# A change to a kernel

A Trainium2 kernel in raw Bass. Each change is traced through the code before it is run; then its result is given, and at the end why.

## The inputs

From the reference program:

~~~python
kernel_name = 'mk_seq_preln_d1_jaxref_r8_167e5a'
~~~

The reference program's inputs, by name, type and shape:

~~~text
L0_attn_x: float32 [2, 1024, 128]
L0_attn_Wq: float32 [128, 128]
L0_attn_bq: float32 [128]
L0_attn_Wk: float32 [128, 128]
L0_attn_bk: float32 [128]
L0_attn_Wv: float32 [128, 128]
L0_attn_bv: float32 [128]
L0_attn_Wo: float32 [128, 128]
L0_attn_bo: float32 [128]
L0_attn_rel_emb: float32 [32, 16]
L0_ffn_router_w: float32 [8, 128]
L0_ffn_router_b: float32 [8]
L0_ffn_w1: float32 [8, 128, 512]
L0_ffn_b1: float32 [8, 512]
L0_ffn_w2: float32 [8, 512, 128]
L0_ffn_b2: float32 [8, 128]
L0_ffn_gamma: float32 [128]
L0_ffn_beta: float32 [128]
~~~

## The kernel

This version passes the check below. Parts that the changes do not touch are left out, as marked.

~~~python
from contextlib import ExitStack
import numpy as np
import concourse.bass as bass
from concourse import mybir
F32 = mybir.dt.float32
BF16 = mybir.dt.bfloat16
FP16 = mybir.dt.float16
ALU = mybir.AluOpType
ACT = mybir.ActivationFunctionType
AX = mybir.AxisListType
B, N, D, H, HD = 2, 1024, 128, 16, 8
F = 512
NBUCKET, MAXDIST = 32, 128
SCALE = float(HD) ** -0.5
EPS = 1e-5
TILES = B * N // 128
TPB = N // 128
HG = 4
GPB = H // HG
G = B * GPB
NPART = 3
ROWS = NPART * NPART * HD
KS = ROWS
MROW = ROWS
KST = MROW + 2
IC = 512
# ... lines 27 to 30 left out
BW = 384
NEARU = 240
XC = BW // 128
STEPS = [(ic, jb) for ic in range(N // IC) for jb in range(4 * (ic + 1))]
NSTEP = len(STEPS)
FIRST_STEP = {ic: STEPS.index((ic, 0)) for ic in range(N // IC)}
def step_cols(ic, jb):
    off = max(0, jb * 128 - ic * IC)
# ... lines 39 to 60 left out
SPLIT = {SPLIT0: 0, NU - 2: 1}
# ... lines 62 to 77 left out
def places():
    pts, t = [], 0.0
    for s in range(NSTEP):
        ic, jb = STEPS[(s + 1) % NSTEP]
        half = 2 * step_cols(ic, jb)[1] + (640 if near_cols(ic, jb) else 0)
        for pos, cost in enumerate((half, half, 4.2 * step_cols(*STEPS[s])[1])):
# ... lines 84 to 87 left out
    for u in range(NU):
        at = t * (S_START + (S_END - S_START) * done / sum(costs[:-1]))
        if u == NU - 1:
            at = t * M1_AT
        done += costs[u]
        s, pos = next((s, pos) for c, s, pos in pts if c > at % t)
        (own if at >= t else out).setdefault((s, pos), []).append(u)
# ... lines 95 to 103 stand in the diff
    own, out = {}, {}
    slots = [(s, pos) for s in range(FIRST_STEP[1] - 1) for pos in range(3)]
    for u in range(OWN0 + 2, NU - 1):
        own.setdefault(slots[(u - OWN0 - 2) * len(slots) // (NU - 3 - OWN0)], []).append(u)
    own[slots[-1]].append(NU - 1)
    out[slots[-1]] = list(range(FIRST0))
    slots = [(s, pos) for s in range(FIRST_STEP[1] - 1, NSTEP) for pos in range(3)]
# ... lines 111 to 132 left out
def wait_apart(eng, semaphore, value):
    if not isinstance(value, int):
        value = eng.to_reg(value)
        eng.wait_ge(semaphore, 1)
    eng.wait_ge(semaphore, value)
def build(nc, x, early, late, vectors, table, out):
    ctx = ExitStack()
    with ctx:
        def sb(name, shape, dt=F32):
            return ctx.enter_context(nc.sbuf_tensor(name, shape, dt))
        def sem(name):
            return ctx.enter_context(nc.semaphore(name))
        X = sb("X", [128, TILES, D])
        XN = sb("XN", [128, TILES, D])
        xnT = sb("xnT", [128, B, N])
# ... lines 148 to 159 stand in the diff
        NM = sb("NM", [128, 2, 16])
        MC = sb("MC", [128, 2, 4, 2, HG], BF16)
        mrow = sb("mrow", [8, 2, IC], BF16)
        junk = sb("junk", [128, NSM, HG, 256], BF16)
        eps = sb("eps", [128, 1])
        idb = sb("idb", [128, 128], BF16)
        flb = sb("flb", [128, 64 + 128], BF16)
        warm = sb("warm", [128, 1])
        tmp4 = sb("tmp4", [128, TILES])
        early_s = sb("early_s", [128, 5 * D + 64 + 8 + 2 * XC])
        wq_s, wk_s, wv_s, idf = (early_s[:, i * D:(i + 1) * D] for i in range(4))
        flp = early_s[:, 4 * D:5 * D + 64]
        cols = early_s[:, 5 * D + 64:5 * D + 72]
        mk_s = early_s[:, 5 * D + 72:5 * D + 72 + 2 * XC].rearrange("p (a c o) -> p a c o", a=2, o=1)
        late_s = sb("late_s", [128, D + 2 * F])
        wo_s, w1_s = late_s[:, 0:D], late_s[:, D:D + F]
        w2_s = late_s[:, D + F:D + 2 * F].rearrange("p (t d) -> p t d", d=D)
        rows = sb("rows", [128, 5, D])
        table_s = sb("table_s", [NBUCKET, H + 2 * BW])
        emb_s = table_s[:, 0:H]
        oh_s = table_s[:, H:H + 2 * BW].rearrange("p (a x) -> p a x", a=2)
        Ff = sb("Ff", [128, XC, H])
        F16 = sb("F16", [128, 2, XC, H], FP16)
        Fr = sb("Fr", [128, XC, H], BF16)
        st6 = sb("st6", [128, TILES, 6])
        mv = sb("mv", [128, TILES, 2])
        sd = sb("sd", [128, TILES])
        rs = sb("rs", [128, TILES])
        U = sb("U", [128, 2, IC])
        Z = sb("Z", [128, 2, IC])
        mhalf = sb("mhalf", [128, 4])
        work = QS[:, :, :, :, :].rearrange("p b q a n -> p (b q a n)").bitcast(F32)
        X1 = work[:, 4 * IC:8 * IC].rearrange("p (t d) -> p t d", d=D)
        T2 = [work[:, 8 * IC:9 * IC], work[:, 9 * IC:10 * IC]] + [
            OT[:, 0:1, c * IC:(c + 1) * IC].rearrange("p o n -> p (o n)") for c in range(2)]
        tT = work[:, 10 * IC:12 * IC].rearrange("p (c n) -> p c n", c=2)
# ... lines 196 to 201 stand in the diff
        ST = ps[:, 0:4, :].rearrange("p (b h) n -> p b h n", b=2)
        SM = ps[:, 4:4 + NSM, :]
        OV = ps[:, 7, :]
        qk_d = nc.dram_tensor("qk_scratch", (2, 2, NPART * G, HG * HD, IC), BF16, kind="Internal")
        f16_d = nc.dram_tensor("f16_scratch", (2, BW, H), FP16, kind="Internal")
        fr_d = nc.dram_tensor("fr_scratch", (BW, H), BF16, kind="Internal")
# ... lines 208 to 210 left out
        s_rows = sem("s_rows")
        s_eps = sem("s_eps")
        s_zero = sem("s_zero")
        s_cst = sem("s_cst")
        s_d0 = sem("s_d0")
        s_var = sem("s_var")
        s_sd = sem("s_sd")
        s_xn = sem("s_xn")
        s_tp = sem("s_tp")
        s_xt = sem("s_xt")
        s_q1 = sem("s_q1")
        s_q3 = [[sem(f"s_q3{b}{x}") for x in "qk"] for b in range(B)]
# ... lines 223 to 234 stand in the diff
        s_qst = [[sem(f"s_qst{b}{c}") for c in range(2)] for b in range(B)]
        s_late = sem("s_late")
# ... lines 237 to 244 stand in the diff
        s_ms = sem("s_ms")
        s_md = [sem(f"s_md{i}") for i in range(2)]
        s_str = sem("s_str")
        s_exp = sem("s_exp")
        s_pv = sem("s_pv")
# ... lines 250 to 262 left out
        e_v3 = sem("e_v3"); e_r3 = sem("e_r3")
        e_sc = sem("e_sc")
        e_u = sem("e_u")
# ... lines 266 to 294 stand in the diff
            def gather(g, c0, c1, done):
                b, hg = g // GPB, g % GPB
                num = NUM[:, b * TPB:(b + 1) * TPB, :].rearrange("p t d -> p (t d)")
                for h in range(HG):
                    r0 = 32 * hg + HD * h
                    sp.dma_start(DEN[r0:r0 + HD, b, c0:c1], OT[32 * h + HD:32 * h + 2 * HD, g, c0:c1]).then_inc(done, 16)
                for h in range(HG):
                    r0 = 32 * hg + HD * h
                    sp.dma_start(num[r0:r0 + HD, c0:c1], OT[32 * h:32 * h + HD, g, c0:c1]).then_inc(done, 16)
            sp.wait_ge(s_f, 1)
            sp.dma_start(bass.AP(fr_d, 0, [[H, 128], [128 * H, XC], [1, H]]), Fr[:, :, :]).then_inc(s_fst[0], 16)
            sp.wait_ge(s_f, 2)
# ... lines 307 to 333 stand in the diff
                sp.wait_ge(s_ov, 2 + 2 * (g + 1))
                gather(g, 0, N, s_g[g // GPB])
            def load(g, p, sums=()):
                move_m(p, 1, g)
# ... lines 338 to 341 left out
                move_m(1 - p, 0, g + 1)
                sp.wait_ge(s_str, 2 * NSTEP * g + 2 * (FIRST_STEP[1] + 4))
                load_half(g + 2, p, 0)
                for k in sums[1:]:
                    gather_all(k)
            def second_half(g, p):
                sp.wait_ge(s_str, 2 * NSTEP * (g - 1))
                load_half(g, p, 1)
            for r in range(0, G // 2 - 2):
                for p in range(2):
                    load(2 * r + p, p)
            load(G - 4, 0, sums=(0, 1))
            load(G - 3, 1, sums=(2, 3))
            move_m(0, 1, G - 2)
            second_half(G - 1, 1)
            gather_all(4)
            move_m(1, 0, G - 1)
            gather_all(5)
            move_m(1, 1, G - 1)
            gather_all(6)
            for c in range(2):
                sp.wait_ge(s_ov, 2 + 2 * (G - 1) + c + 1)
                gather(G - 1, c * IC, (c + 1) * IC, s_g[2 + c])
            ov = out.rearrange("b (t p) d -> p (b t) d", p=128)
            for c in range(4):
                sp.wait_ge(e_u, c + 1)
                sp.dma_start(ov[:, 4 * c:4 * c + 4, :],
                             U[:, c % 2, :].rearrange("p (t d) -> p t d", t=4)).then_inc(e_out[c % 2], 16)
            sp.wait_ge(e_out[0], 32)
# ... lines 371 to 429 stand in the diff
                ins.then_inc(s_p2, 1)
                pool.wait_ge(s_p2, np2[0])
            def rstd(c, dst, ready, done, n):
                pool.wait_ge(ready, n)
                v = tmp4[:, 4 * c:4 * c + 4]
                own(nc.gpsimd.tensor_scalar(v, mv[:, 4 * c:4 * c + 4, 1], EPS, None, ALU.add))
                nc.gpsimd.tensor_tensor(dst[:, 4 * c:4 * c + 4], v, mhalf[:, :], ALU.pow).then_inc(done, 1)
            def add_rows(c):
                pool.wait_ge(e_pe["t"], c + 1)
                t = T2[c].rearrange("p (t d) -> p t d", d=D)
                nc.gpsimd.tensor_tensor(t, t, rows[:, 4:5, :].broadcast_to([128, 4, D]), ALU.add).then_inc(e_tb, 1)
                x1 = X1[:, 4 * c:4 * c + 4, :]
                nc.gpsimd.tensor_tensor(x1, x1, rows[:, 3:4, :].broadcast_to([128, 4, D]), ALU.add).then_inc(e_xb, 1)
            own(nc.gpsimd.memset(tmp4[:, :], 0.0))
# ... lines 444 to 448 left out
            rstd(0, rs, e_v3, e_r3, 1)
            add_rows(2)
            rstd(1, rs, e_v3, e_r3, 2)
            rstd(3, sd, e_v2, e_r2, 4)
            add_rows(3)
            rstd(2, rs, e_v3, e_r3, 3)
            rstd(3, rs, e_v3, e_r3, 4)
        @block.scalar
        def _(act):
# ... lines 458 to 461 left out
            def turned(b, half):
                act.wait_ge(s_tp, TASK["T", b, half] + 1)
                nc.scalar.copy(xnT[:, b, half * IC:(half + 1) * IC], ps[:, BANK["T", b, half], :]).then_inc(s_xt, 1)
            def first_parts(b, c):
                for qk in range(2):
# ... lines 467 to 477 stand in the diff
                nc.scalar.copy(NBH[:, :, 32 * i:32 * i + 32],
                               ps[:, FLIP_BANK[i], :].rearrange("p (c h) -> p h c", h=H)).then_inc(s_nbh, 1)
            def deviation(k):
# ... lines 481 to 505 stand in the diff
                off, w = step_cols(*STEPS[s])
                for q in range(2):
                    act.wait_ge(s_str, 2 * NSTEP * g + 2 * s + q + 1)
                    if q == 0:
                        act.wait_ge(s_pv, NSTEP * g + s + 1)
                    nc.scalar.activation(PT[:, s % 3, 2 * q:2 * q + 2, off:off + w],
                                         ST[:, q, :, off:off + w], ACT.Exp).then_inc(s_exp, 1)
            def sums(g, ic):
                act.wait_ge(s_pv, NSTEP * g + 3 + (NSTEP if ic else FIRST_STEP[1]))
                nc.scalar.copy(OT[:, bass.ds(g, 1), ic * IC:(ic + 1) * IC].rearrange("p o n -> p (o n)"),
                               OV[:, :]).then_inc(s_ov, 1)
            def group(g, last=False):
                for s in range(NSTEP):
                    if s + 1 < NSTEP:
# ... lines 520 to 528 left out
            def task(n):
                kind, c = TASKS2[n]
                bank = ps[:, BANKS2[n], :]
                if kind == "t":
                    act.wait_ge(e_pe["t"], c + 1)
                    nc.scalar.copy(tT[:, c % 2, :], bank).then_inc(e_tTs, 1)
                elif kind[0] == "h":
                    f = int(kind[1])
                    act.wait_ge(e_pe["h"], h_count(n))
                    nc.scalar.activation(hid[c % 2][:, f * IC:(f + 1) * IC], bank, ACT.Relu,
                                         bias=cols[:, 4 + f:5 + f]).then_inc(e_hs, 1)
# ... lines 540 to 548 left out
        def _(dve):
# ... lines 550 to 554 left out
            nc.vector.memset(eps[:, :], EPS).then_inc(s_eps, 1)
            nc.vector.memset(OV[:, :], 0.0).then_inc(s_ov, 2)
# ... lines 557 to 559 left out
            def stats0(k):
# ... lines 561 to 566 left out
                last.then_inc(s_var, 1)
            def norm(k):
                dve.wait_ge(s_sd, k + 1)
                own(nc.vector.reciprocal(rs[:, 4 * k:4 * k + 4], sd[:, 4 * k:4 * k + 4]))
                for t in range(4 * k, 4 * k + 4):
                    last = nc.vector.tensor_scalar(XN[:, t, :], X[:, t, :], mv[:, t, 0:1], rs[:, t:t + 1],
                                                   ALU.subtract, ALU.mult)
                last.then_inc(s_xn, 1)
            def split(c, qk):
                k = c * 2 + qk
                dve.wait_ge(s_q1, k + 1)
                bank = ps[:, BANK["QK"[qk], 0, c], :]
                q = QS[:, 0, qk, :, c * IC:(c + 1) * IC]
                R_ = R[0][:, k, :]
                own(nc.vector.scalar_tensor_tensor(R_, bank, cols[:, qk:qk + 1], q[:, 0, :],
                                                   ALU.add, ALU.subtract))
                mid = nc.vector.tensor_copy(q[:, 1, :], R_).then_inc(s_mid, 1)
                if qk:
                    dve.wait_ge(s_mid, k + 1)
                    nc.vector.tensor_tensor(q[:, 2, :], R_, q[:, 1, :], ALU.subtract).then_inc(s_q3[0][1], 1)
            def bias_table():
                got = ps[:, BANK["F", 0, 0], 0:2 * XC * H].rearrange("p (a c h) -> p a c h", a=2, c=XC)
                mask = [mk_s[:, a, :, :].broadcast_to([128, XC, H]) for a in range(2)]
                dve.wait_ge(s_tp, TASK["F", 0, 0] + 1)
                nc.vector.scalar_tensor_tensor(Fr[:, :, :], got[:, 1, :, :], SCALE, mask[1],
                                               ALU.mult, ALU.add).then_inc(s_f, 1)
                own(nc.vector.scalar_tensor_tensor(Ff[:, :, :], got[:, 0, :, :], SCALE / BSC, mask[0],
                                                   ALU.mult, ALU.add))
# ... lines 595 to 606 stand in the diff
            bias_table()
            stats0(1)
            norm(1)
            nc.vector.tensor_copy(idb[:, :], idf[:, :]).then_inc(s_cst, 1)
            nc.vector.tensor_copy(flb[:, :], flp[:, :]).then_inc(s_cst, 1)
# ... lines 612 to 622 stand in the diff
                if u[0] == "m":
                    half = u[1]
                    nc.vector.tensor_copy(mrow[:, half, :], bank.bitcast(BF16)[0:8, 0:IC]).then_inc(s_smf, 1)
                    return
                ib, heads = u[1], u[2]
                if u[0] == "far":
                    w, piece = u[4], u[5]
                    nc.vector.tensor_reduce(FM[:, ib, heads[0]:heads[-1] + 1, piece],
                                            bank[:, 0:w * len(heads)].rearrange("p (h n) -> p h n", n=w),
# ... lines 632 to 638 stand in the diff
                                                              FM[:, ib, h, 2:3])
                    last.then_inc(s_smf, 1)
                if k in SPLIT:
                    half = SPLIT[k]
                    dve.wait_ge(s_smf, NU * g + k + NSM + 1)
                    fm = FM[:, 4 * half:4 * half + 4, :, :].rearrange("p i h q -> p (i h) q")
                    nm = NM[:, half, :]
                    m0, m1 = (MC[:, half, :, q, :] for q in range(2))
                    v = 4 * g + 2 * half
                    nc.vector.tensor_reduce(nm, fm, AX.X, ALU.max, negate=True).then_inc(s_dm, 1)
                    dve.wait_ge(s_dm, v + 1)
                    nm3 = nm.rearrange("p (i h) -> p i h", h=HG)
                    nc.vector.tensor_copy(m0, nm3).then_inc(s_dm, 1)
# ... lines 652 to 658 stand in the diff
                        i = RECIP_AFTER.index(k)
                        if i == 0:
# ... lines 661 to 671 stand in the diff
                    unit(g, p, NU - 1)
                    units(g + 1, 1 - p)
            unit(G - 2, 0, NU - 1)
            units(G - 1, 1, with_reciprocals=True)
            unit(G - 1, 1, NU - 1)
# ... lines 677 to 681 left out
            def invert(c, part, parts):
                w = IC // parts
                if c >= 2:
                    dve.wait_ge(s_g[1], 128 * (GPB - 1))
                    dve.wait_ge(s_g[c], 128)
                den = DEN[:, c // 2, (c % 2) * IC + part * w:(c % 2) * IC + (part + 1) * w]
                own2(nc.vector.reciprocal(den, den))
            def normalise(c):
# ... lines 690 to 692 left out
                nc.vector.tensor_tensor(num, num, DEN[:, c // 2, (c % 2) * IC:(c % 2 + 1) * IC],
                                        ALU.mult).then_inc(e_at, 1)
# ... lines 695 to 701 left out
            def residual(c):
                dve.wait_ge(e_pe["y"], c + 1)
                nc.vector.tensor_tensor(X1[:, 4 * c:4 * c + 4, :].rearrange("p t d -> p (t d)"),
                                        ps[:, BANKS2[TASKS2.index(("y", c))], :],
                                        X[:, 4 * c:4 * c + 4, :].rearrange("p t d -> p (t d)"), ALU.add).then_inc(e_x1, 1)
# ... lines 707 to 715 left out
            def ffn_sum(c):
# ... lines 717 to 720 left out
                nc.vector.tensor_tensor(Z[:, c % 2, :].rearrange("p (t d) -> p t d", d=D), got,
                                        T2[c].rearrange("p (t d) -> p t d", d=D),
                                        ALU.add).then_inc(e_z, 1)
# ... lines 724 to 772 left out
        def _(pe):
            def task_f():
                for k in range(2 * XC):
                    last = nc.tensor.matmul(ps[:, BANK["F", 0, 0], k * H:(k + 1) * H],
# ... lines 777 to 779 left out
            def task_t(b, half):
                pe.wait_ge(s_xn, 2 * b + half + 1)
                for i in range(4):
                    last = nc.tensor.transpose(ps[:, BANK["T", b, half], i * 128:(i + 1) * 128],
                                               XN[:, b * TPB + 4 * half + i, :], idf[:, :])
                last.then_inc(s_tp, 1)
            def task_qk(b, c, qk):
                pe.wait_ge(s_xt, 2 * b + c + 1)
                nc.tensor.matmul(ps[:, BANK["QK"[qk], b, c], :], (wq_s, wk_s)[qk][:, :],
                                 xnT[:, b, c * IC:(c + 1) * IC], start=True, stop=True).then_inc(s_tp, 1)
            def task_v(b, half):
                for i in range(4):
                    j0 = (4 * half + i) * 128
                    last = nc.tensor.matmul(ps[:, BANK["V", b, half], i * 128:(i + 1) * 128],
                                            xnT[:, b, j0:j0 + 128], wv_s[:, :], start=True, stop=True)
                last.then_inc(s_tp, 1)
            def task_qks(b, c):
# ... lines 797 to 804 stand in the diff
            task_f()
            pe.wait_ge(s_early, 16)
            task_t(0, 0)
            task_qks(0, 0)
            task_t(0, 1)
# ... lines 810 to 812 left out
            pe.wait_ge(s_f, 2)
            pe.wait_ge(s_ov, 2)
            pe.wait_ge(s_cst, 2)
# ... lines 816 to 824 stand in the diff
                pe.wait_ge(s_smf, NU * g + k + 1)
                if u[0] == "m":
                    half = u[1]
                    pe.wait_ge(s_ms, 2 * g + half + 1)
                    for i in range(4):
                        last = nc.tensor.transpose(bank.bitcast(BF16)[0:8, i * 128:(i + 1) * 128],
                                                   MC[:, half, i, :, :].rearrange("p q h -> p (q h)"), idb[:, :])
                    last.then_inc(s_smr, 1)
                    return
                ib, heads = u[1], u[2]
                if u[0] == "far":
                    j0, w = u[3], u[4]
                else:
                    j0, w = max(0, ib - 1) * 128, 128 if ib == 0 else 256
                cuts = [(j0, w)] if j0 // IC == (j0 + w - 1) // IC else [(j0, IC - j0), (IC, j0 + w - IC)]
                for i, h in enumerate(heads):
                    for j, n in cuts:
                        last = nc.tensor.matmul(bank[:, i * w + j - j0:i * w + j - j0 + n],
                                                QA[0:KS, p, ib // 4, h, (ib % 4) * 128:(ib % 4 + 1) * 128],
                                                KA[0:KS, p, j // IC, h, j % IC:j % IC + n], start=True, stop=True)
                last.then_inc(s_smr, 1)
            def scores(g, p, s, q):
                ic, jb = STEPS[s]
                off, w = step_cols(ic, jb)
                near = near_cols(ic, jb)
                if q == 0 and jb == 0:
                    pe.wait_ge(s_md[ic], 16 * g + 16)
                pe.wait_ge(s_exp, 2 * NSTEP * g + 2 * s + q + 1)
                for h in range(2 * q, 2 * q + 2):
                    last = nc.tensor.matmul(ST[:, q, h % 2, off:off + w],
                                            KA[0:KST, p, jb // 4, h, (jb % 4) * 128:(jb % 4 + 1) * 128],
                                            QA[0:KST, p, ic, h, off:off + w], start=True, stop=not near,
# ... lines 857 to 863 stand in the diff
                for q in range(2 if near else 0):
                    for h in range(2 * q, 2 * q + 2):
                        for c, u0, n in near:
# ... lines 867 to 873 stand in the diff
                ic, jb = STEPS[s]
                off, w = step_cols(ic, jb)
                if jb == 0:
# ... lines 877 to 883 stand in the diff
            def task(n):
                kind, c = TASKS2[n]
                bank = ps[:, BANKS2[n], :]
                if n == 0:
                    pe.wait_ge(s_late, 16)
                    pe.wait_ge(s_smf, NSM + NU * G)
                if BANKS2[n] >= 6 and n < len(WITHIN) + 8:
                    pe.wait_ge(s_ov, 2 + 2 * G)
# ... lines 892 to 925 left out
            def group(g, p, load, last=False, first=False):
                def s_units_at(s, pos):
                    for k in (OWN_UNITS0 if first else OWN_UNITS).get((s, pos), []):
                        unit(g, p, k)
                    if not last:
                        for k in (NEXT_UNITS0 if first else NEXT_UNITS).get((s, pos), []):
                            if k in HALF_UNITS:
                                pe.wait_ge(s_ldqk[1 - p][HALF_UNITS[k]], 96 * load)
                            unit(g + 1, 1 - p, k)
                for s in range(NSTEP):
                    if s + 1 < NSTEP:
# ... lines 937 to 943 stand in the diff
                    s_units_at(s, 0)
                    if at:
# ... lines 946 to 954 stand in the diff
                        for n in tasks_at(s):
# ... lines 956 to 966 stand in the diff
                        pe.wait_ge(s_r, 2)
                    task_v(1, V_AT[k])
                if k in HALF_UNITS:
                    pe.wait_ge(s_ldqk[0][HALF_UNITS[k]], 96)
                unit(0, 0, k)
            pe.wait_ge(s_r, 4)
            pe.wait_ge(s_vc, 4)
            nc.tensor.matmul(ps[0:64, 0, 0:64], flb[:, 0:64], flb[:, 0:64], start=True, stop=True).then_inc(s_pv, 3)
            pe.wait_ge(s_tt, 1)
            for q in range(2):
                scores(0, 0, 0, q)
                unit(0, 0, OWN0 + q)
            biases(0, 0)
            group(0, 0, 1, first=True)
            group(1, 1, 2)
            for r in range(1, G // 2 - 1):
                for p in range(2):
                    group(2 * r + p, p, r + 1 + p)
            group(G - 2, 0, G // 2)
            group(G - 1, 1, 0, last=True)
            for n in range(len(WITHIN), len(TASKS2)):
                if n == len(WITHIN):
                    pe.wait_ge(s_exp, 2 + 2 * NSTEP * G)
# ... lines 990 to 992 left out
def stage0_tasks():
    order = [("F", 0, 0)]
    for half in range(2):
        order += [("T", 0, half), ("Q", 0, half), ("K", 0, half)]
    order += [("V", 0, 0), ("V", 0, 1)]
    order += [("T", 1, 0), ("T", 1, 1), ("Q", 1, 0), ("K", 1, 0), ("Q", 1, 1), ("K", 1, 1), ("V", 1, 0), ("V", 1, 1)]
    bank = {("F", 0, 0): 6}
    bank.update({("T", 0, 0): 0, ("T", 0, 1): 1, ("Q", 0, 0): 2, ("K", 0, 0): 3, ("Q", 0, 1): 4,
                 ("K", 0, 1): 5, ("V", 0, 0): 0, ("V", 0, 1): 1,
                 ("T", 1, 0): 2, ("T", 1, 1): 3, ("Q", 1, 0): 0, ("K", 1, 0): 1, ("Q", 1, 1): 2,
# ... lines 1003 to 1009 stand in the diff
    large = exact + (np.log(np.maximum(n, 1).astype(np.float32) / np.float32(exact))
                     / np.float32(np.log(MAXDIST / exact)) * np.float32(NBUCKET - exact)).astype(np.int32)
    return np.where(n < exact, np.maximum(n, 0), np.minimum(large, NBUCKET - 1))
def _constants():
    n = np.arange(BW) - 127
    oh = np.zeros((NBUCKET, BW), np.float32)
# ... lines 1016 to 1019 left out
    m = np.arange(BW)
    nr = 255 - m
    okr = nr >= 0
    ohr = np.zeros((NBUCKET, BW), np.float32)
# ... lines 1024 to 1032 left out
def kernel(L0_attn_x, L0_attn_Wq, L0_attn_bq, L0_attn_Wk, L0_attn_bk, L0_attn_Wv, L0_attn_bv, L0_attn_Wo,
# ... lines 1034 to 1047 left out
    late = _np.concatenate([_np.asarray(L0_attn_Wo).T, _np.asarray(L0_ffn_w1)[0], w2], axis=1)
    vectors = _np.stack([_np.asarray(v) for v in (L0_attn_bv, L0_attn_bo, L0_ffn_gamma, L0_ffn_beta,
# ... lines 1050 to 1064 left out
~~~

## The check

Each version is built for the chip and then run in the instruction-level simulator with its race detector on. The run must end, and the outputs must be finite and agree with the reference within bounds. A version can fail by a data race, a semaphore race, a deadlock, NaN or inf, wrong values, a read of memory that it has not written, or a refusal by the build. The simulator fills memory that was never written with NaN and refuses most reads of bytes that still belong to an earlier tile. The race detector takes semaphore waits and drains, with what follows from them, as order. Queue order serves between TensorE's matmuls and transposes, except in the row-tile case below; on another engine it does not order a compute instruction's write after an earlier compute instruction's read, whatever the distance. It also counts as data races, when nothing orders them, two engines on one PSUM bank and 32-partition quadrant, reads included; two matmuls from different row tiles of one tiling mode into one bank and quadrant; and two Pool instructions in which different Q7 cores both read or both write the same 16 partitions, the cores being counted from each operand's start partition. A wait on an engine's compute instruction covers its earlier compute instructions. Most reads of SBUF or PSUM bytes last written under another tensor's name are refused, padding included.

## Change 1, to the kernel above

~~~diff
--- before.py
+++ after.py
@@ -95,9 +95,9 @@
     return out, own
 S_START, S_END, M1_AT = 0.15, 1.03, 1.06
 NEXT_UNITS, OWN_UNITS = places()
-QK_AT = {1: (0, 0), 3: (0, 1), 5: (1, 0), 7: (1, 1)}
-REMAINDER_AT = {4: (0, 0), 6: (0, 1), 8: (1, 0), 10: (1, 1)}
-V_AT = {9: 0, 11: 1}
+T_AT = {2: 0, 4: 1}
+QK_AT = {5: (0, 0), 6: (0, 1), 7: (1, 0), 8: (1, 1)}
+V_AT = {10: 0, 12: 1}
 RECIP_AFTER = (6, 14, 22, 30)
 OWN0 = 17
 def places0():
@@ -148,12 +148,9 @@
         QS = sb("QS", [128, B, 2, NPART, N], BF16)
         QA = sb("QA", [128, 2, 2, HG, IC], BF16)
         KA = sb("KA", [128, 2, 2, HG, IC], BF16)
-        TT = sb("TT", [128, 2, HG, NEARU], FP16)
-        TL = sb("TL", [128, NEARU, H], FP16)
-        NB = sb("NB", [128, 2, HG, 256], BF16)
+        TT = sb("TT", [128, GPB, HG, NEARU], FP16)
         NBH = sb("NBH", [128, H, 256], BF16)
-        VA = sb("VA", [128, G, TPB, HG * HD])
-        VG = sb("VG", [128, 2, TPB, HG, 2 * HD])
+        VG = sb("VG", [128, TPB, G, HG, 2 * HD])
         PT = sb("PT", [128, 3, HG, IC])
         OT = sb("OT", [128, G, N])
         FM = sb("FM", [128, TPB, HG, 3])
@@ -196,6 +193,7 @@
         hid = [work[:, 0:4 * IC],
                KA[:, 0:1, :, :, :].rearrange("p o c h n -> p (o c h n)").bitcast(F32)]
         R = [PT[:, 1, :, :], OT[:, 4:6, :].rearrange("p g (c n) -> p (g c) n", n=IC)]
+        TL = OT[:, 6:8, :].rearrange("p g n -> p (g n)").bitcast(FP16)[:, 0:NEARU * H]
         rev = PT[:, 0, :, :].rearrange("p h n -> p (h n)").bitcast(BF16)
         NUM, DEN = XN, xnT
         ps = ctx.enter_context(nc.psum_tensor("ps", [128, 8, 512], F32))
@@ -223,12 +221,14 @@
         s_mid = sem("s_mid")
         s_r = sem("s_r")
         s_p0 = sem("s_p0")
+        s_p1 = sem("s_p1")
         s_vc = sem("s_vc")
         s_v = sem("s_v")
         s_f = sem("s_f")
         s_fst = [sem(f"s_fst{i}") for i in range(2)]
         s_rev = sem("s_rev")
         s_tl = sem("s_tl")
+        s_nbd = sem("s_nbd")
         s_tt = sem("s_tt")
         s_flip = sem("s_flip")
         s_nbh = sem("s_nbh")
@@ -237,8 +237,6 @@
         s_xb = sem("s_xb")
         s_ldqk = [[sem(f"s_ldqk{p}{i}") for i in range(2)] for p in range(2)]
         s_warm = sem("s_warm")
-        s_nb = sem("s_nb")
-        s_vg = sem("s_vg")
         s_smr = sem("s_smr")
         s_smf = sem("s_smf")
         s_dm = sem("s_dm")
@@ -266,29 +264,31 @@
         s_p2 = sem("s_p2")
         e_out = [sem(f"e_out{i}") for i in range(2)]
         block = ctx.enter_context(nc.Block())
+        GN = HG * HD * IC
+        PN = G * GN
+        def load_q(eng, g, p, c):
+            for u in range(NPART):
+                eng.dma_start(QA[u * NPART * HD:(u + 1) * NPART * HD, p, c, :, :].rearrange("r h n -> r (h n)"),
+                              bass.AP(qk_d, g * GN + 2 * c * NPART * PN, [[HG * IC, HD], [PN, NPART], [1, HG * IC]])
+                              ).then_inc(s_ldqk[p][c], 16)
+        def load_k(eng, g, p, c):
+            for u in range(NPART):
+                eng.dma_start(KA[u * NPART * HD:(u + 1) * NPART * HD, p, c, :, :].rearrange("r h n -> r (h n)"),
+                              bass.AP(qk_d, g * GN + ((2 * c + 1) * NPART + u) * PN,
+                                      [[HG * IC, HD], [0, NPART], [1, HG * IC]])).then_inc(s_ldqk[p][c], 16)
         @block.sync
         def _(sp):
             xv = x.rearrange("b (t p) d -> p (b t) d", p=128)
             for k in range(2 * B):
                 sp.dma_start(X[:, 4 * k:4 * k + 4, :], xv[:, 4 * k:4 * k + 4, :]).then_inc(s_x[k], 16)
-                if k == 1:
-                    sp.dma_start(rows[:, :, :], bass.AP(vectors.tensor, 0, [[0, 128], [D, 5], [1, D]])).then_inc(s_rows, 16)
-            sp.dma_start(late_s[:, :], late).then_inc(s_late, 16)
-            GN = HG * HD * IC
-            PN = G * GN
+            sp.dma_start(rows[:, :, :], bass.AP(vectors.tensor, 0, [[0, 128], [D, 5], [1, D]])).then_inc(s_rows, 16)
             def store(b, c, qk):
                 sp.wait_ge(s_q3[b][qk], c + 1)
                 sp.dma_start(bass.AP(qk_d, (2 * c + qk) * NPART * PN + b * GPB * GN, [[IC, 128], [PN, NPART], [1, IC]]),
                              QS[:, b, qk, :, c * IC:(c + 1) * IC]).then_inc(s_qst[b][c], 16)
             def load_half(g, p, c):
-                at = g * GN + 2 * c * NPART * PN
-                rows_q = [[HG * IC, HD], [PN, NPART], [1, HG * IC]]
-                rows_k = [[HG * IC, HD], [0, NPART], [1, HG * IC]]
-                for u in range(NPART):
-                    r0 = u * NPART * HD
-                    for tile, start, pattern in ((QA, at, rows_q), (KA, at + (NPART + u) * PN, rows_k)):
-                        sp.dma_start(tile[r0:r0 + NPART * HD, p, c, :, :].rearrange("r h n -> r (h n)"),
-                                     bass.AP(qk_d, start, pattern)).then_inc(s_ldqk[p][c], 16)
+                load_q(sp, g, p, c)
+                load_k(sp, g, p, c)
             def move_m(p, half, g):
                 wait_apart(sp, s_smf, NU * g + (NU - 1 if half else UNITS.index(("m", 0))) + NSM + 1)
                 sp.dma_start(QA[MROW:MROW + 2, p, half, :, :], mrow[:, half, :]).then_inc(s_md[half], 16)
@@ -307,27 +307,22 @@
             for part in range(2):
                 sp.dma_start(bass.AP(f16_d, part * BW * H, [[H, 128], [128 * H, XC], [1, H]]),
                              F16[:, part, :, :]).then_inc(s_fst[1], 16)
-            sp.wait_ge(s_fst[0], 16)
-            sp.dma_start(rev[:, :], bass.AP(fr_d, 0, [[H, 128], [1, 256 * H]])).then_inc(s_rev, 16)
             store(0, 0, 0)
             store(0, 0, 1)
-            sp.wait_ge(s_fst[1], 32)
-            sp.wait_ge(s_zero, 1)
             sp.wait_ge(s_qst[0][0], 32)
-            load_half(0, 0, 0)
-            for part in range(2):
-                sp.dma_start(TL[64 * part:64 * part + 64, :, :].rearrange("r u h -> r (u h)"),
-                             bass.AP(f16_d, part * BW * H, [[H, 64], [1, NEARU * H]])).then_inc(s_tl, 16)
+            load_q(sp, 0, 0, 0)
             store(0, 1, 0)
             store(0, 1, 1)
             sp.wait_ge(s_qst[0][1], 32)
-            load_half(0, 0, 1)
+            load_q(sp, 0, 0, 1)
+            move_m(0, 0, 0)
+            sp.wait_ge(s_zero, 3)
             load_half(1, 1, 0)
             load_half(1, 1, 1)
-            move_m(0, 0, 0)
             for c in range(2):
                 for qk in range(2):
                     store(1, c, qk)
+            sp.dma_start(late_s[:, :], late).then_inc(s_late, 16)
             for c in range(2):
                 sp.wait_ge(s_qst[1][c], 32)
             def gather_all(g):
@@ -371,59 +366,54 @@
             sp.wait_ge(e_out[1], 32)
         @block.gpsimd
         def _(pool):
-            nc.gpsimd.memset(KA[64:KST, :, :, :, :].rearrange("p q c h n -> p (q c h n)"), 1.0).then_inc(s_zero, 1)
-            pool.wait_ge(s_zero, 1)
-            nc.gpsimd.memset(VG[:, :, :, :, :], 1.0).then_inc(s_zero, 1)
-            nc.gpsimd.memset(mhalf[:, :], -0.5).then_inc(s_p2, 1)
-            def copy_v(g, p):
-                nc.gpsimd.tensor_copy(VG[:, p, :, :, 0:HD],
-                                      VA[:, bass.ds(g, 1), :, :].rearrange("p o t (h d) -> p (o t) h d", d=HD)
-                                      ).then_inc(s_vg, 1)
-            def copy_nb(hg, p):
-                nc.gpsimd.tensor_copy(NB[:, p, :, :], NBH[:, bass.ds(HG * hg, HG), :]).then_inc(s_nb, 1)
-            def copy_tt(hg, p):
-                nc.gpsimd.tensor_copy(TT[:, p, :, :].rearrange("p h u -> p u h"),
-                                      TL[:, :, bass.ds(HG * hg, HG)]).then_inc(s_tt, 1)
+            def ones(p):
+                nc.gpsimd.memset(KA[64:KST, p, :, :, :].rearrange("p c h n -> p (c h n)"), 1.0).then_inc(s_zero, 1)
             def add_bv(b):
                 for half in range(2):
                     pool.wait_ge(s_vc, 2 * b + half + 1)
-                    v = VA[:, b * GPB:(b + 1) * GPB, 4 * half:4 * half + 4, :]
-                    bv = rows[:, 0, :].rearrange("p (g o r) -> p g o r", g=GPB, o=1)
-                    nc.gpsimd.tensor_tensor(v, v, bv.broadcast_to([128, GPB, 4, HG * HD]), ALU.add).then_inc(s_v, 1)
+                    v = VG[:, 4 * half:4 * half + 4, b * GPB:(b + 1) * GPB, :, 0:HD].rearrange("p t g h d -> p t (g h) d")
+                    bv = rows[:, 0, :].rearrange("p (o x d) -> p o x d", o=1, d=HD)
+                    nc.gpsimd.tensor_tensor(v, v, bv.broadcast_to([128, 4, H, HD]), ALU.add).then_inc(s_v, 1)
+            def second_batch_norm(k):
+                pool.wait_ge(s_var, k + 1)
+                v = tmp4[:, 4 * k:4 * k + 4]
+                nc.gpsimd.tensor_scalar(v, mv[:, 4 * k:4 * k + 4, 1], EPS, None, ALU.add).then_inc(s_p1, 1)
+                pool.wait_ge(s_p1, 2 * k - 3)
+                nc.gpsimd.tensor_tensor(rs[:, 4 * k:4 * k + 4], v, mhalf[:, :], ALU.pow).then_inc(s_p1, 1)
+                pool.wait_ge(s_p1, 2 * k - 2)
+                for t in range(4 * k, 4 * k + 4):
+                    last = nc.gpsimd.tensor_scalar(XN[:, t, :], X[:, t, :], mv[:, t, 0:1], rs[:, t:t + 1],
+                                                   ALU.subtract, ALU.mult)
+                last.then_inc(s_xn, 1)
+            ones(0)
+            pool.wait_ge(s_zero, 1)
+            nc.gpsimd.memset(mhalf[:, :], -0.5).then_inc(s_p2, 1)
             for c in range(2):
                 pool.wait_ge(s_mid, 2 * c + 1)
                 q = QS[:, 0, 0, :, c * IC:(c + 1) * IC]
                 nc.gpsimd.tensor_tensor(q[:, 2, :], R[0][:, 2 * c, :], q[:, 1, :], ALU.subtract).then_inc(s_q3[0][0], 1)
+            pool.wait_ge(s_p2, 1)
+            second_batch_norm(2)
+            second_batch_norm(3)
+            pool.wait_ge(s_xn, 4)
+            ones(1)
             pool.wait_ge(s_zero, 2)
+            nc.gpsimd.memset(VG[:, :, :, :, HD:2 * HD].rearrange("p t g h d -> p (t g h) d"), 1.0).then_inc(s_zero, 1)
             pool.wait_ge(s_rows, 16)
             add_bv(0)
-            pool.wait_ge(s_v, 2)
-            copy_v(0, 0)
-            copy_v(1, 1)
-            pool.wait_ge(s_tl, 32)
-            copy_tt(0, 0)
-            copy_tt(1, 1)
             for k in range(4):
                 c, qk = k // 2, k % 2
                 q = QS[:, 1, qk, :, c * IC:(c + 1) * IC]
                 pool.wait_ge(s_r, k + 1)
+                nc.gpsimd.tensor_tensor(R[1][:, k, :], R[1][:, k, :], q[:, 0, :], ALU.subtract).then_inc(s_p0, 1)
+                pool.wait_ge(s_p0, 2 * k + 1)
                 nc.gpsimd.tensor_copy(q[:, 1, :], R[1][:, k, :]).then_inc(s_p0, 1)
-                pool.wait_ge(s_p0, k + 1)
+                pool.wait_ge(s_p0, 2 * k + 2)
                 nc.gpsimd.tensor_tensor(q[:, 2, :], R[1][:, k, :], q[:, 1, :], ALU.subtract).then_inc(s_q3[1][qk], 1)
             add_bv(1)
-            pool.wait_ge(s_nbh, 8)
-            copy_nb(1, 1)
             pool.wait_ge(s_xn, 4)
             for t in range(TILES):
                 nc.gpsimd.tensor_tensor(X[:, t, :], X[:, t, :], rows[:, 1, :], ALU.add).then_inc(s_xb, 1)
-            pool.wait_ge(s_v, 4)
-            for r in range(0, G // 2 - 1):
-                for p in range(2):
-                    g = 2 * r + p
-                    pool.wait_ge(s_pv, NSTEP * g + NSTEP + 3)
-                    copy_nb((2 * r + 2) % GPB + p, p)
-                    copy_tt((2 * r + 2) % GPB + p, p)
-                    copy_v(g + 2, p)
             np2 = [1]
             def own(ins):
                 np2[0] += 1
@@ -467,11 +457,14 @@
                     act.wait_ge(s_tp, TASK["QK"[qk], b, c] + 1)
                     nc.scalar.activation(QS[:, b, qk, 0, c * IC:(c + 1) * IC], ps[:, BANK["QK"[qk], b, c], :],
                                          ACT.Identity, bias=cols[:, qk:qk + 1]).then_inc(s_q1, 1)
+                    if b:
+                        nc.scalar.activation(R[1][:, 2 * c + qk, :], ps[:, BANK["QK"[qk], b, c], :],
+                                             ACT.Identity, bias=cols[:, qk:qk + 1]).then_inc(s_r, 1)
             def copy_v(b):
                 for half in range(2):
                     act.wait_ge(s_tp, TASK["V", b, half] + 1)
-                    nc.scalar.copy(VA[:, b * GPB:(b + 1) * GPB, 4 * half:4 * half + 4, :].rearrange("p g t r -> p t g r"),
-                                   ps[:, BANK["V", b, half], :].rearrange("p (t g r) -> p t g r", t=4, g=GPB)
+                    nc.scalar.copy(VG[:, 4 * half:4 * half + 4, b * GPB:(b + 1) * GPB, :, 0:HD].rearrange("p t g h d -> p t (g h) d"),
+                                   ps[:, BANK["V", b, half], :].rearrange("p (t x d) -> p t x d", t=4, d=HD)
                                    ).then_inc(s_vc, 1)
             def copy_nbh(i):
                 act.wait_ge(s_flip, i + 1)
@@ -481,25 +474,38 @@
                 act.wait_ge(s_var, k + 1)
                 nc.scalar.activation(sd[:, 4 * k:4 * k + 4], mv[:, 4 * k:4 * k + 4, 1], ACT.Sqrt,
                                      bias=eps[:, :]).then_inc(s_sd, 1)
+            def copy_tt(hg):
+                nc.scalar.copy(TT[:, hg, :, :], TL.rearrange("p (u h) -> p h u", h=H)[:, HG * hg:HG * hg + HG, :]).then_inc(s_tt, 1)
             deviation(0)
             turned(0, 0)
             deviation(1)
+            act.wait_ge(s_fst[0], 16)
+            act.dma_start(rev[:, :], bass.AP(fr_d, 0, [[H, 128], [1, 256 * H]])).then_inc(s_rev, 16)
             act.wait_ge(s_early, 16)
             first_parts(0, 0)
             turned(0, 1)
             first_parts(0, 1)
             copy_v(0)
-            for i in range(4):
+            act.wait_ge(s_zero, 1)
+            act.wait_ge(s_qst[0][0], 32)
+            load_k(act, 0, 0, 0)
+            for i in range(0, 8, 2):
                 copy_nbh(i)
-            deviation(2)
-            deviation(3)
-            for i in range(4, 8):
-                copy_nbh(i)
+            act.wait_ge(s_qst[0][1], 32)
+            load_k(act, 0, 0, 1)
+            act.wait_ge(s_fst[1], 32)
+            for part in range(2):
+                act.dma_start(TL[64 * part:64 * part + 64, :],
+                              bass.AP(f16_d, part * BW * H, [[H, 64], [1, NEARU * H]])).then_inc(s_tl, 16)
             turned(1, 0)
             turned(1, 1)
             first_parts(1, 0)
+            act.wait_ge(s_tl, 32)
+            copy_tt(0)
             first_parts(1, 1)
             copy_v(1)
+            for hg in range(1, GPB):
+                copy_tt(hg)
             act.wait_ge(s_warm, 1)
             nc.scalar.activation(warm[:, :], eps[:, :], ACT.Exp).then_inc(s_warm, 1)
             def exps(g, s):
@@ -595,12 +601,10 @@
                 own(nc.vector.tensor_copy(F16[:, 0, :, :], Ff[:, :, :]))
                 own(nc.vector.tensor_tensor(Ff[:, :, :], Ff[:, :, :], F16[:, 0, :, :], ALU.subtract))
                 nc.vector.tensor_scalar(F16[:, 1, :, :], Ff[:, :, :], LSC, None, ALU.mult).then_inc(s_f, 1)
-            def remainder(c, qk):
-                k = 2 * c + qk
-                dve.wait_ge(s_q1, 4 + k + 1)
-                nc.vector.scalar_tensor_tensor(R[1][:, k, :], ps[:, BANK["QK"[qk], 1, c], :], cols[:, qk:qk + 1],
-                                               QS[:, 1, qk, 0, c * IC:(c + 1) * IC],
-                                               ALU.add, ALU.subtract).then_inc(s_r, 1)
+            def copy_nbh(i):
+                dve.wait_ge(s_flip, i + 1)
+                nc.vector.tensor_copy(NBH[:, :, 32 * i:32 * i + 32],
+                                      ps[:, FLIP_BANK[i], :].rearrange("p (c h) -> p h c", h=H)).then_inc(s_nbd, 1)
             stats0(0)
             norm(0)
             dve.wait_ge(s_early, 16)
@@ -612,11 +616,11 @@
             for c in range(2):
                 for qk in range(2):
                     split(c, qk)
+            for i in range(1, 8, 2):
+                copy_nbh(i)
             for k in range(2, 4):
                 stats0(k)
-            for k in range(2, 4):
-                norm(k)
-            def unit(g, p, k, direct=False):
+            def unit(g, p, k):
                 u = UNITS[k]
                 bank = SM[:, k % NSM, :]
                 wait_apart(dve, s_smr, NU * g + k + 1)
@@ -632,7 +636,7 @@
                                             AX.X, ALU.max).then_inc(s_smf, 1)
                 else:
                     w = 128 if ib == 0 else 256
-                    nb = NBH if direct else NB[:, p, :, :]
+                    nb = NBH[:, (g % GPB) * HG:(g % GPB + 1) * HG, :]
                     for i, h in enumerate(heads):
                         last = nc.vector.tensor_tensor_reduce(junk[:, k % NSM, i, 0:w], bank[:, i * w:(i + 1) * w],
                                                               nb[:, h, 256 - w:256], 1.0, NEG, ALU.add, ALU.max,
@@ -652,7 +656,6 @@
                     dve.wait_ge(s_dm, v + 2)
                     nc.vector.tensor_tensor(m1, nm3, m0, ALU.subtract).then_inc(s_ms, 1)
             def units(g, p, with_reciprocals=False):
-                dve.wait_ge(s_nb, g)
                 for k in range(NU - 1):
                     unit(g, p, k)
                     if with_reciprocals and k in RECIP_AFTER:
@@ -661,11 +664,10 @@
                             dve.wait_ge(s_g[0], 128 * GPB)
                         den = DEN[:, 0, 128 * i:128 * i + 128]
                         nc.vector.reciprocal(den, den).then_inc(s_rc, 1)
-            dve.wait_ge(s_nbh, 8)
+            dve.wait_ge(s_nbh, 4)
+            dve.wait_ge(s_nbd, 4)
             for k in range(NU - 1):
-                if k in REMAINDER_AT:
-                    remainder(*REMAINDER_AT[k])
-                unit(0, 0, k, direct=True)
+                unit(0, 0, k)
             for r in range(0, G // 2 - 1):
                 for p in range(2):
                     g = 2 * r + p
@@ -797,8 +799,10 @@
                 for qk in range(2):
                     task_qk(b, c, qk)
             def task_flip(i):
-                if i >= 2:
-                    pe.wait_ge(s_nbh, i - 1)
+                if FLIP_BANK[i] < 2:
+                    pe.wait_ge(s_vc, 2)
+                if i >= 4:
+                    pe.wait_ge(s_nbd if i % 2 else s_nbh, (i - 4) // 2 + 1)
                 nc.tensor.matmul(ps[:, FLIP_BANK[i], :], flb[:, 64:192], rev[:, 512 * i:512 * i + 512],
                                  start=True, stop=True).then_inc(s_flip, 1)
             pe.wait_ge(s_tab, 16)
@@ -816,9 +820,6 @@
             pe.wait_ge(s_rev, 16)
             for i in range(8):
                 task_flip(i)
-            pe.wait_ge(s_q3[0][1], 1)
-            task_t(1, 0)
-            task_t(1, 1)
             def unit(g, p, k):
                 u = UNITS[k]
                 bank = SM[:, k % NSM, :]
@@ -857,7 +858,7 @@
                                             skip_group_check=True)
                 if not near:
                     last.then_inc(s_str, 1)
-            def biases(p, s):
+            def biases(hg, s):
                 ic, jb = STEPS[s]
                 off, w = step_cols(ic, jb)
                 near = near_cols(ic, jb)
@@ -867,7 +868,7 @@
                             for e in range(2):
                                 r0 = 64 * c + 32 * e
                                 last = nc.tensor.matmul(ST[r0:r0 + 32, q, h % 2, off:off + n], flb[:, 32 * e:32 * e + 32],
-                                                        TT[:, p, h, u0:u0 + n], start=False, stop=True,
+                                                        TT[:, hg, h, u0:u0 + n], start=False, stop=True,
                                                         skip_group_check=True)
                     last.then_inc(s_str, 1)
             def values(g, p, s):
@@ -877,7 +878,7 @@
                     pe.wait_ge(s_ov, 2 * g + ic + 2)
                 pe.wait_ge(s_exp, 2 * NSTEP * g + 2 * s + 4)
                 for h in range(HG):
-                    last = nc.tensor.matmul(OV[32 * h:32 * h + 2 * HD, off:off + w], VG[:, p, jb, h, :],
+                    last = nc.tensor.matmul(OV[32 * h:32 * h + 2 * HD, off:off + w], VG[:, jb, g, h, :],
                                             PT[:, s % 3, h, off:off + w], start=(jb == 0),
                                             stop=(jb == 4 * ic + 3), skip_group_check=True)
                 last.then_inc(s_pv, 1)
@@ -937,7 +938,7 @@
                         at = (g, p, s + 1)
                     else:
                         at = None if last else (g + 1, 1 - p, 0)
-                        if not last:
+                        if g + 1 < GPB:
                             pe.wait_ge(s_tt, g + 2)
                     if at:
                         scores(*at, 0)
@@ -946,9 +947,10 @@
                         scores(*at, 1)
                     s_units_at(s, 1)
                     if at:
-                        biases(*at[1:])
-                    if s == 0:
-                        pe.wait_ge(s_vg, g + 1)
+                        biases(at[0] % GPB, at[2])
+                    if s == 0 and g % GPB == 0:
+                        pe.wait_ge(s_v, 2 + 2 * (g // GPB))
+                        pe.wait_ge(s_zero, 3)
                     values(g, p, s)
                     s_units_at(s, 2)
                     if last:
@@ -956,11 +958,12 @@
                             task(n)
             HALF_UNITS = {0: 0, min(k for k, u in enumerate(UNITS) if u[0] != "m" and u[1] >= 4): 1}
             pe.wait_ge(s_q3[0][1], 2)
-            pe.wait_ge(s_nbh, 8)
+            pe.wait_ge(s_nbh, 4)
+            pe.wait_ge(s_nbd, 4)
             for k in range(OWN0):
+                if k in T_AT:
+                    task_t(1, T_AT[k])
                 if k in QK_AT:
-                    if k == min(QK_AT):
-                        pe.wait_ge(s_vc, 2)
                     task_qk(1, *QK_AT[k])
                 if k in V_AT:
                     if k == min(V_AT):
@@ -1003,7 +1006,7 @@
                  ("K", 1, 1): 3, ("V", 1, 0): 0, ("V", 1, 1): 1})
     return {t: n for n, t in enumerate(order)}, bank
 TASK, BANK = stage0_tasks()
-FLIP_BANK = [6 + i % 2 for i in range(8)]
+FLIP_BANK = [6, 7, 0, 1, 6, 7, 0, 1]
 def _bucket(n):
     n = np.asarray(n)
     exact = NBUCKET // 2
~~~

### Trace

**1. The hunks.**
- Schedule tables: `T_AT` new, `QK_AT` and `V_AT` moved, `REMAINDER_AT` gone.
- Tiles: `TT` holds GPB groups, `VG` holds all G groups. `NB`, `VA` and the `TL` tile are gone; `TL` is now an FP16 view of `OT[:, 6:8, :]`.
- Semaphores: `s_p1`, `s_nbd` added; `s_nb`, `s_vg` removed.
- `load_q`/`load_k` split out of `load_half`. SP: `rows` and `late_s` loads moved, `rev` and `TL` loads removed, `move_m(0, 0, 0)` moved up, `s_zero` wait now 3.
- Pool: `ones(p)`, `second_batch_norm`, `add_bv` on `VG`, in-place subtract on `R[1]`, copy loop removed.
- ACT: writes `R[1]`, `VG`, `TT`; issues `rev`, `load_k`, `TL` DMAs; even `copy_nbh`.
- DVE: odd `copy_nbh`; `norm(2..3)` and `remainder` removed; `NBH` read directly.
- - PE: `task_flip` waits, `task_t(1, ·)` inside the unit loop, new `s_v`/`s_zero` waits, the `s_tt` wait now under `if g + 1 < GPB`; `FLIP_BANK` = 6, 7, 0, 1 twice.

**2. Space, bytes per partition.** Removed: TT 3840, TL 7680, NB 4096, VA 8192, VG 4096, total 27904. Added: TT 7680, VG 8·8·4·16·4 = 16384, total 24064. The footprint shrinks. `TL` needs 7680 bytes of the 8192 in `OT[:, 6:8]`, apart from `R[1]` in `OT[:, 4:6]`, under the name OT throughout.

**3. `s_xn` with two incrementing engines.** DVE gives 1 and 2, Pool gives 3 and 4. Can Pool count early? Pool first waits `s_mid >= 1` and `>= 3`. These come from `split`, which follows `norm(1)` on DVE, and a wait on an engine's compute instruction covers its earlier compute instructions. `s_p1` waits: k=2 gives 1, 2; k=3 gives 3, 4, matching the increments. `mhalf` is covered by `pool.wait_ge(s_p2, 1)`. The counts are unambiguous.

**4. Flip banks.** i=0, 1 use banks 6, 7 after `s_f >= 2` and `s_ov >= 2`. i=2, 3 use banks 0, 1 after `s_vc >= 2`, the last ACT read of V0. i=4 waits `s_nbh >= 1` (copy 0, bank 6), i=5 `s_nbd >= 1` (copy 1, bank 7), i=6 `s_nbh >= 2` (copy 2, bank 0), i=7 `s_nbd >= 2` (copy 3, bank 1). ACT reads only banks 6 and 0, DVE only 7 and 1, and they write disjoint `NBH` columns. PE and DVE then wait for 4 of each.

**5. Cycle through the prologue?** ACT's `copy_v(0)` precedes `act.wait_ge(s_qst[0][0], 32)`, so flips 2 and 3 can go. The stores need `s_q3[0]`, from `split` (before DVE's `copy_nbh`) and Pool's first loop. SP's `move_m(0, 0, 0)` needs the ("m", 0) unit. That needs PE units below `OWN0`, which need `s_ldqk[0][·] >= 96` (48 from SP, 48 from ACT, all issued earlier), `s_xn`, and ACT's `turned`. None waits on SP lines after `move_m`. `s_zero >= 3` needs only Pool. `s_tt >= 1` comes after `first_parts(1, 0)`, whose tasks are at k=5, 6. No cycle is found.

**6. Batch-1 banks on PE.** k=2, 4 write T into banks 2, 3, after `s_q3[0][1] >= 2` covers the `split` reads. k=5, 6 write banks 0, 1 after the flip copies. k=7 writes bank 2 with `s_xt >= 4`, covering both `turned` reads; k=8 likewise. V at k=10 waits `s_r >= 2`, now the second ACT activation of K(1,0), covering all reads of banks 0 and 1. `s_r >= 4` and `s_vc >= 4` precede the bank-0 matmul. `s_tp` order still matches `TASK`.

**7. `KA` ones against loads.** `ones(p)` writes partitions 64..73; loads write rows 0..71, an overlap on 64..71. `load_k(act, 0, 0, ·)` follows `s_zero >= 1`; `load_half(1, 1, ·)` follows `s_zero >= 3`. Both are ordered.

**8. `VG`: the memset against its readers and writers.** Pool's memset writes columns 8:16, ACT columns 0:8, disjoint bytes. PE waits `s_v` (2 at g=0, 4 at g=4) and `s_zero >= 3` before `values`. Cross-engine order holds.

**9. Pool neighbours under the Q7 rule.** The Trainium skill, GPSIMD Engine Reference, states that core k serves partitions 16k..16k+15 and that consecutive Pool instructions are no barrier between cores. The check counts cores from each operand's start partition. `ones(p)` starts at partition 64, so core 0 writes partitions 64..73; a full-height instruction has core 4 write them. Each neighbour needs a wait.
- `ones(0)` is first, and `pool.wait_ge(s_zero, 1)` follows it.
- `ones(1)` is preceded by `pool.wait_ge(s_xn, 4)`, the last norm instruction, which covers all earlier Pool work.
- `pool.wait_ge(s_zero, 2)` follows it, before the `VG` memset.
All other Pool operands start at partition 0. The rule is met.

**10. Pool same-engine hazards.** `R[1]` subtract (after `s_r >= k+1`, covering `q[:, 0]` too), then wait 2k+1, copy, wait 2k+2, subtract: counts 1..8 match. `X += bo` follows the norm reads by `s_xn >= 4`. The later `memset(tmp4)` overwrites what the pow read; `s_p1` and `s_xn` waits cover it. `mv` is rewritten in the epilogue after long chains.

**11. `TL` inside OT.** DMA write, `s_tl >= 32`, then ACT reads: `copy_tt(0..3)`. Later ACT's `sums(6, ·)`/`sums(7, ·)` write those bytes. On ACT queue order does not order a compute instruction's write after an earlier compute instruction's read. Chain: PE waits `s_tt >= g+2` for g=0..2, so 4 at g=2; `sums(6)` waits `s_pv` of later PE work. Ordered. `R[1]` in `OT[:, 4:6]`: Pool reads precede `add_bv(1)`, PE waits `s_v >= 4` at g=4 step 0, and `sums(4)` follows by `s_pv`. Ordered. ACT's first write to `R[1]` has no prior user.

**12. `rev` in `PT[:, 0]`.** Loaded after `s_fst[0] >= 16`; PE's `s_rev` wait stays. `s_f >= 1` needs only `task_f`, so ACT's early wait does not stall the chain. Exps write PT after scores, which follow the flips on PE.

**13. `late_s` and `rows`.** `s_late` is waited at task 0; `s_rows` before `add_bv(0)`. `QA` rows `MROW..` from `move_m` are disjoint from rows 0..71.

**14. Values.** The remainder is now fp32(bank + bias) minus the bf16 part, the same quantity. `(var + EPS) ** -0.5` replaces sqrt and reciprocal; the Trainium skill does not say how exact Pool's pow is. Head order `(g h) d` matches `h·8 + d`. `biases(at[0] % GPB, ·)` picks group 1 for g+1=5. The `(g h)` merge holds: g step 64 = 4·16. `NBH` slice uses Python g. The initial count of `s_smf` is left out.

**15. Weighing.** No certain fault appears. The riskiest new accesses are `ones(1)` among full-height Pool instructions, closed by `pool.wait_ge(s_xn, 4)` and `pool.wait_ge(s_zero, 2)`, and the reuse of `OT[:, 6:8]`, closed by `pe.wait_ge(s_tt, g + 2)`. The forecast is a pass.

Verdict before the run: it passes the check (chance of passing: 66 in 100).

### Result

The version passed the check. It also gave the right result on a Trainium2 chip.

## Why change 1 passed

A near version failed with a data race:

~~~text
RaceCondition: Serialization hazard (Pool instruction with Q7 core 4 writing SBUF partitions 64-79 then Pool instruction with Q7 core 0 writing SBUF partitions 64-79): the earlier instruction is Pool instruction #21 and engine Pool is only synchronized with Pool instructions through #17 when the current instruction issues; two Q7 cores both reading, or both writing, the same 16 SBUF partitions at the same time can corrupt data and hang the Pool engine (seen on trn2 hardware). Make the Pool engine wait for the earlier instruction's completion before it issues the current one.
Earlier instruction:
[cut]
~~~

From that version to this one:

~~~diff
--- before.py
+++ after.py
@@ -396,4 +396,5 @@
             second_batch_norm(2)
             second_batch_norm(3)
+            pool.wait_ge(s_xn, 4)
             ones(1)
             pool.wait_ge(s_zero, 2)
~~~

The weakest place is `ones(1)`, the memset of `KA[64:KST, p, :, :, :]` (partitions 64..73), which the change puts right behind the full-height `tensor_scalar` writes of `XN` in `second_batch_norm(3)`.

The deciding rule comes from the message: two Q7 cores must not both write the same 16 partitions unordered. With cores counted from the operand's start, the memset has core 0 on 64-79, and a 128-partition write has core 4 there. The Trainium skill, GPSIMD Engine Reference, agrees that consecutive Pool instructions are no barrier between cores.

In the near version the last Pool wait before `ones(1)` is `pool.wait_ge(s_p1, 2 * k - 2)` with k=3, which covers the pow. Four `XN` writes follow it, matching the gap from #17 to #21. So #21 fits the last `XN` write. The current instruction is `ones(1)`: among the printed Pool instructions only `ones` has core 0 on partitions 64-79, `ones(0)` has no printed Pool instruction before it, and the one wait added before `ones(1)` removed the fault.

`pool.wait_ge(s_xn, 4)` closes this. DVE gives counts 1 and 2 and Pool gives 3 and 4, so 4 is that last write. `pool.wait_ge(s_zero, 2)` guards the other side, before the `VG` memset. `ones(0)` is Pool's first printed instruction and `pool.wait_ge(s_zero, 1)` follows it. On trn2 this has been seen to corrupt data and hang the engine, as the message says; the near version was not run on a chip.

The trace in hindsight. Step 9 decided it, naming `pool.wait_ge(s_xn, 4)` before `ones(1)`.

Two claims are false, neither changing the outcome:
- Step 5, "`s_zero >= 3` needs only Pool": Pool first waits on DVE's `s_mid >= 3` and `s_var >= 4`, and DVE's `stats0(3)` follows `copy_nbh(7)`, which needs PE's flips.
- Step 12, "`s_f >= 1` needs only `task_f`": `bias_table()` also follows `norm(0)`, which waits on ACT's `s_sd >= 1`, and `dve.wait_ge(s_early, 16)`.

Step 5's placing of ("m", 0) below `OWN0` and step 9's "All other Pool operands" rested on left-out lines. The simulator and chip results settle step 14's doubt on Pool's pow for these inputs.

To carry over. When a change moves a Pool instruction whose operand starts at a nonzero partition, here the memset from partition 64, in among full-height Pool instructions, check for a completion wait on both sides. The wait, or an explicit drain, before it must cover the last earlier Pool instruction in which a different Q7 core also reads, or also writes, the same 16 partitions, not just one a few instructions back.
